# A change to a kernel

A Trainium2 kernel in raw Bass. Each change is traced through the code before it is run; then its result is given, and at the end why.

## The inputs

From the reference program:

~~~python
kernel_name = 'mk_decoder_postln_d1_seqx_r4_5f9bae'
~~~

The reference program's inputs, by name, type and shape:

~~~text
x: float32 [64, 128, 256]
ctx_512: float32 [64, 128, 128]
L0_attn_W_qkv: float32 [256, 768]
L0_attn_b_qkv: float32 [768]
L0_attn_W_out: float32 [256, 256]
L0_attn_b_out: float32 [256]
L0_xattn_Wq: float32 [256, 256]
L0_xattn_bq: float32 [256]
L0_xattn_Wk: float32 [128, 256]
L0_xattn_bk: float32 [256]
L0_xattn_Wv: float32 [128, 256]
L0_xattn_bv: float32 [256]
L0_xattn_Wo: float32 [256, 256]
L0_xattn_bo: float32 [256]
L0_ffn_gate_w: float32 [256, 64]
L0_ffn_shared_gate_w: float32 [256, 1]
L0_ffn_shared_gate_up_w: float32 [256, 1024]
L0_ffn_shared_down_w: float32 [512, 256]
L0_ffn_expert_gate_up_w: float32 [64, 256, 256]
L0_ffn_expert_down_w: float32 [64, 128, 256]
~~~

## The kernel

This version passes the check below. Parts that the changes do not touch are left out, as marked.

~~~python
from contextlib import ExitStack
import concourse.bass as bass
from concourse import mybir
F32 = mybir.dt.float32
BF16 = mybir.dt.bfloat16
I32 = mybir.dt.int32
U32 = mybir.dt.uint32
ALU = mybir.AluOpType
ACT = mybir.ActivationFunctionType
AX = mybir.AxisListType
P = 128
EPS = 1e-5
TOP_K = 8
CAPACITY = 128
HEADS = 16
A, B, Q, C = 0, 1, 2, 3
PEEL = 6
QUARTERS = 8
SHARED_JOBS = [("xT", A), ("ctxT", B), ("q", A), ("kx", B), ("k", A), ("vx", B), ("v", A),
               ("x1T", B), ("s", A), ("x2T", C), ("logits", C), ("gu0", C), ("qx", B), ("gu1", C),
               ("pT", A), ("gu2", C), ("gu3", C), ("pos", C), ("dn", C), ("y", A), ("yx", Q)]
N_SHARED = 3
assert len(SHARED_JOBS) % N_SHARED == 0
def decoder_layer(nc, x, ctx_in, W_qkv, b_qkv, W_out, b_out, Wq, bq, Wk, bk, Wv, bv, Wo, bo,
                  gate_w, shared_gate_w, shared_gate_up_w, shared_down_w,
                  expert_gate_up_w, expert_down_w, out):
    NSEQ, S, D = x.shape
    DC = ctx_in.shape[2]
    T = NSEQ * S
    PAIRS = NSEQ // 2
    E = gate_w.shape[1]
    FS = shared_down_w.shape[0]
    FB = FS // P
    DH = D // HEADS
    KB = D // P
    SCALE = 1.0 / DH ** 0.5
    ROW = D + E + 1
    assert S == P and D == 2 * P and DC == P and FB == 4 and E == 64 and PAIRS > PEEL
    assert expert_down_w.shape[1] == P
    x_pairs = x.rearrange("(n u) p d -> n p u d", u=2)
    ctx_pairs = ctx_in.rearrange("(n u) p d -> n p u d", u=2)
    slot_table = nc.dram_tensor("slot_table", [E * CAPACITY, ROW], F32, kind="Internal")
    slots_by_expert = slot_table[:, :].rearrange("(e c) f -> e c f", c=CAPACITY)
    slots_by_place = slot_table[:, :].rearrange("(e c) f -> c e f", c=CAPACITY)
    resid_table = nc.dram_tensor("resid_table", [T + CAPACITY, D], F32, kind="Internal")
    resid_table2 = nc.dram_tensor("resid_table2", [T + CAPACITY, D], F32, kind="Internal")
# ... lines 47 to 49 left out
    with es:
        def sb(name, shape, dt=F32):
            return es.enter_context(nc.sbuf_tensor(name, shape, dt))
        def psum(name):
            return es.enter_context(nc.psum_tensor(name, [P, 512], F32))
        def sem(name):
            return es.enter_context(nc.semaphore(name))
        RING = 4
        ident = sb("ident", [P, P])
        before = sb("before", [P, P], BF16)
# ... lines 60 to 69 left out
        zero_pair = sb("zero_pair", [P, 2, D])
        w_qk = sb("w_qk", [P, KB, 2 * D])
        w_v = sb("w_v", [P, KB, D])
        w_vT = sb("w_vT", [P, KB, D])
        w_out = sb("w_out", [P, KB, D])
        w_vo = sb("w_vo", [P, KB, D])
        w_q = sb("w_q", [P, KB, D])
        w_k = sb("w_k", [P, D])
        w_vx = sb("w_vx", [P, D])
        w_o = sb("w_o", [P, KB, D])
        w_gate = sb("w_gate", [P, KB, E + 1])
        w_gu = sb("w_gu", [P, KB, 2 * FS])
        w_dn = sb("w_dn", [P, FB, D])
        b_qk = sb("b_qk", [P, 4])
        b_v = sb("b_v", [P, KB])
        b_q = sb("b_q", [P, KB])
        b_q1 = sb("b_q1", [P, KB])
        b_qm = sb("b_qm", [P, 2, KB])
        b_k = sb("b_k", [P, KB])
        b_vx = sb("b_vx", [P, KB])
# ... lines 90 to 92 left out
        bout_rows = sb("bout_rows", [P, 2, D])
        x_in = [sb(f"x_in{i}", [P, 2, D]) for i in range(2)]
# ... lines 95 to 166 left out
        FT = 4
        f_in = [sb(f"f_in{i}", [P, FT, D]) for i in range(2)]
        f_in = [buffer[:] for buffer in f_in]
        f_in += [w_gu[:, i].rearrange("p (t d) -> p t d", t=FT) for i in range(KB)]
        f_in2 = [probsT_all[:, 2 * i:2 * i + 2].rearrange("p a n q -> p (a n q)")
                 .rearrange("p (t d) -> p t d", t=FT) for i in range(4)]
# ... lines 173 to 180 left out
        o_ps = psum("o_ps")
        shared_ps = [psum(f"shared_ps{i}") for i in range(N_SHARED)]
        bank_of = {job: shared_ps[i % N_SHARED] for i, (job, _) in enumerate(SHARED_JOBS)}
        done = {job: sem(f"{job}_done") for job, _ in SHARED_JOBS}
        drained = {job: sem(f"{job}_out") for job, _ in SHARED_JOBS}
        score_done = sem("score_done")
        max_done = sem("max_done")
        exp_done = sem("exp_done")
        probT_done = sem("probT_done")
        probT_out = sem("probT_out")
        recip_done, norm_done = sem("recip_done"), sem("norm_done")
        o_done = [sem(f"o_done{u}") for u in range(2)]
        o_out = [sem(f"o_out{u}") for u in range(2)]
        consts = sem("consts")
        carried = [sem("carried_pool"), sem("carried_vector")]
        pool_step = sem("pool_step")
        loaded_w = sem("loaded_w")
        tables_set, slots_filled = sem("tables_set"), sem("slots_filled")
        pre = sem("pre")
        pre_pe = sem("pre_pe")
        x_loaded = [sem(f"x_loaded{i}") for i in range(2)]
        ctx_loaded = [sem(f"ctx_loaded{i}") for i in range(2)]
        xb_done, x1b_done = sem("xb_done"), sem("x1b_done")
        s_max_done = sem("s_max_done")
        ve1_done, rstd1_done, ve2_done, rstd2_done = (sem(n) for n in ("ve1_done", "rstd1_done", "ve2_done", "rstd2_done"))
        s_rsum_done, st1_done, mv1_done, x1_done = (sem(n) for n in ("s_rsum_done", "st1_done", "mv1_done", "x1_done"))
        st2_done, mv2_done, x2_done = (sem(n) for n in ("st2_done", "mv2_done", "x2_done"))
        ex_done = sem("ex_done")
        gate_step = sem("gate_step")
        chosen_done, sg_done = (sem(n) for n in ("chosen_done", "sg_done"))
        place_step, slot_done = sem("place_step"), sem("slot_done")
        th_done = [sem(f"th_done{j}") for j in range(FB)]
# ... lines 213 to 224 left out
        def wait(eng, s, n):
            if not isinstance(n, int) or n > 0:
                eng.wait_ge(s, n)
        def carry_wait(eng):
            eng.sem_inc(carried[eng is nc.vector], 1)
        def ticks(eng, tick, lags, peel, unroll, total):
            for t in range(peel):
                tick(t, t)
            with eng.Fori(peel // unroll, total // unroll) as r:
                for u in range(unroll):
                    tick(r * unroll + u, u)
            for t in range(total, total + lags):
                tick(t, t)
        def on(t, lag, total=PAIRS):
            return not isinstance(t, int) or 0 <= t - lag < total
        def bank_free(pe, job, t):
            names = [n for n, _ in SHARED_JOBS]
            i, back = names.index(job), 0
            while True:
                i -= N_SHARED
                if i < 0:
                    i += len(names)
                    back += 1
                if isinstance(t, int) and t - back < 0:
                    return
                name, lag = SHARED_JOBS[i]
                if on(t - back, lag):
                    pe.wait_ge(drained[name], t - back - lag + 1)
                    return
        def half_count(n, i, inc=16):
            return n * (inc // 2) + (inc - i % 2 * (inc // 2))
        def lap(n, k, inc=16, ring=2 * RING):
            return n * (inc // ring) + (inc - k % ring * (inc // ring))
        def nth(n, q):
            return n * QUARTERS + (q + 1)
        def column(n):
            return bass.ds(n, 1)
        W_LOADS = 18
        FILLS = C
        F_STEPS = T // (P * FT)
        RESID_STORES = 2
        block = es.enter_context(nc.Block())
        @block.sync
        def _(sp):
            for dst, src in ((x_in[0][:], x_pairs[0]),):
                sp.dma_start(dst, src).then_inc(x_loaded[0], 16)
            with nc.allow_non_contiguous_dma(reason="bias vectors, once"):
                sp.dma_start(w_v[:], W_qkv[:, 2 * D:3 * D].rearrange("(k p) n -> p k n", p=P)).then_inc(loaded_w, 16)
                sp.dma_start(w_out[:], W_out.rearrange("(k p) n -> p k n", p=P)).then_inc(loaded_w, 16)
                sp.dma_start(w_qk[:], W_qkv[:, 0:2 * D].rearrange("(k p) n -> p k n", p=P)).then_inc(loaded_w, 16)
                sp.dma_start(b_qk[:], b_qkv[0:2 * D].rearrange("(m p) -> p m", p=P)).then_inc(loaded_w, 16)
                sp.dma_start(b_v[:], b_qkv[2 * D:3 * D].rearrange("(m p) -> p m", p=P)).then_inc(loaded_w, 16)
                sp.dma_start(bout_rows[:, 0, :], b_out.rearrange("(o n) -> o n", o=1).to_broadcast([P, D])).then_inc(loaded_w, 16)
                sp.dma_start(bout_rows[:, 1, :], bo.rearrange("(o n) -> o n", o=1).to_broadcast([P, D])).then_inc(loaded_w, 16)
                sp.dma_start(w_q[:], Wq.rearrange("(k p) n -> p k n", p=P)).then_inc(loaded_w, 16)
                sp.dma_start(w_k[:], Wk[:, :]).then_inc(loaded_w, 16)
                sp.dma_start(w_vx[:], Wv[:, :]).then_inc(loaded_w, 16)
                sp.dma_start(w_o[:], Wo.rearrange("(k p) n -> p k n", p=P)).then_inc(loaded_w, 16)
                sp.dma_start(b_q[:], bq.rearrange("(m p) -> p m", p=P)).then_inc(loaded_w, 16)
                sp.dma_start(b_k[:], bk.rearrange("(m p) -> p m", p=P)).then_inc(loaded_w, 16)
                sp.dma_start(b_vx[:], bv.rearrange("(m p) -> p m", p=P)).then_inc(loaded_w, 16)
                sp.dma_start(w_gate[:, :, 0:E], gate_w.rearrange("(k p) n -> p k n", p=P)).then_inc(loaded_w, 16)
                sp.dma_start(w_gate[:, :, E:E + 1], shared_gate_w.rearrange("(k p) n -> p k n", p=P)).then_inc(loaded_w, 16)
                sp.dma_start(w_gu[:], shared_gate_up_w.rearrange("(k p) n -> p k n", p=P)).then_inc(loaded_w, 16)
                sp.dma_start(w_dn[:], shared_down_w.rearrange("(k p) n -> p k n", p=P)).then_inc(loaded_w, 16)
            sp.wait_ge(consts, 1)
            sp.dma_start(resid_table[T:T + CAPACITY, :], spare_rows[:, 0:D]).then_inc(tables_set, 16)
            sp.dma_start(resid_table2[T:T + CAPACITY, :], spare_rows[:, 0:D]).then_inc(tables_set, 16)
            def tick(t, i):
                if on(t + 1, A):
                    wait(sp, done["xT"], t)
                    wait(sp, xb_done, t)
                    sp.dma_start(x_in[(i + 1) % 2][:], x_pairs[t + 1]).then_inc(x_loaded[(i + 1) % 2], 16)
                if isinstance(t, int) and t < FILLS:
                    part = slice(t * (E // FILLS), (t + 1) * (E // FILLS))
                    sp.dma_start(slots_by_place[:, part, :],
                                 spare_rows[:].unsqueeze(1).to_broadcast([P, E // FILLS, ROW])).then_inc(slots_filled, 16)
                if on(t, A):
                    wait(sp, done["ctxT"], t - 1)
                    sp.dma_start(ctx_sb[i % 2][:], ctx_pairs[t]).then_inc(ctx_loaded[i % 2], 16)
                if on(t, C):
                    c, ci = t - C, (i - C) % 2
                    sp.wait_ge(drained["dn"], c + 1)
                    sp.dma_start(resid_pairs2[c], zero_pair[:]).then_inc(resid_stored[ci], 16)
                    sp.dma_start(resid_pairs[c], z_sb[ci][:]).then_inc(resid_stored[ci], 16)
# ... lines 310 to 316 left out
            def load_weights(n, i):
                sp.dma_start(we_gu[i][:], expert_gate_up_w[n].rearrange("(k p) f -> p k f", p=P)).then_inc(expert_loaded[i], 16)
                sp.dma_start(we_dn[i][:], expert_down_w[n]).then_inc(expert_loaded[i], 16)
            def load_slots(n, i):
                sp.dma_start(xg[i][:], slots_by_expert[n]).then_inc(expert_loaded[i], 16)
# ... lines 322 to 337 left out
            def load_resid(n, i):
                sp.dma_start(f_in[i], f_tiles[n]).then_inc(f_loaded[i], 16)
                sp.dma_start(f_in2[i], f_tiles2[n]).then_inc(f_loaded[i], 16)
# ... lines 341 to 347 left out
        def _(pe):
            def transpose_pair(bank, tile, cols=KB):
                for kb in range(cols):
                    for u in range(2):
                        m = pe.transpose(bank[:, kb * 256 + u * P:kb * 256 + (u + 1) * P],
                                         tile[:, u, kb * P:(kb + 1) * P], ident[:])
                return m
            def project_T(bank, w, col, rhs, blocks=KB):
                for mb in range(2):
                    for kb in range(blocks):
                        lhsT = w[:, kb, col + mb * P:col + (mb + 1) * P] if blocks > 1 else w[:, mb * P:(mb + 1) * P]
                        m = pe.matmul(bank[:, mb * 256:(mb + 1) * 256], lhsT,
                                      rhs[:, kb, :] if blocks > 1 else rhs[:, :],
                                      start=(kb == 0), stop=(kb == blocks - 1))
                return m
            def project(bank, lhs, w, blocks=KB):
                for u in range(2):
                    for kb in range(blocks):
                        lhsT = lhs[:, kb, u * P:(u + 1) * P] if blocks > 1 else lhs[:, u * P:(u + 1) * P]
                        m = pe.matmul(bank[:, u * 256:(u + 1) * 256], lhsT,
                                      w[:, kb, :] if blocks > 1 else w[:, :],
                                      start=(kb == 0), stop=(kb == blocks - 1))
                return m
            pe.wait_ge(consts, 1)
            pe.wait_ge(loaded_w, 16 * W_LOADS)
            for kb in range(KB):
                for mb in range(2):
                    m = pe.transpose(shared_ps[0][:, mb * 256 + kb * P:mb * 256 + (kb + 1) * P],
                                     w_v[:, kb, mb * P:(mb + 1) * P], ident[:])
            m.then_inc(pre_pe, 1)
            pe.wait_ge(pre, 3)
            for mb in range(2):
                for kb in range(KB):
                    m = pe.matmul(shared_ps[1][:, mb * 256:(mb + 1) * 256], w_vT[:, kb, mb * P:(mb + 1) * P],
                                  w_out[:, kb, :], start=(kb == 0), stop=(kb == KB - 1))
            for n, w in ((0, w_out), (1, w_o)):
                for kb in range(KB):
                    m = pe.matmul(shared_ps[2][:, n * 256:(n + 1) * 256], bv_rows[:, n, kb, :], w[:, kb, :],
                                  start=(kb == 0), stop=(kb == KB - 1))
            m.then_inc(pre_pe, 1)
            pe.wait_ge(pre, 6)
            def scores(t, i, q):
                b, bi = t - Q, (i - Q) % 2
                u, g = q // 4, q % 4
                if q == 0:
                    pe.wait_ge(drained["qx"], b + 1)
                    pe.wait_ge(drained["kx"], b + 1)
                wait(pe, exp_done, nth(b, q - 2))
                rows = slice(32 * g, 32 * g + 32)
                for mb in range(2):
                    for par in range(2):
                        n = 2 * mb + par
                        m = pe.matmul(score_ps[q % 2][:, n * P:(n + 1) * P],
                                      qx[bi][rows, mb, par, u * P:(u + 1) * P],
                                      kx[bi][rows, mb, u * P:(u + 1) * P], start=True, stop=True)
                m.then_inc(score_done, 1)
            def turn_probs(t, i, q):
                b = t - Q
                pe.wait_ge(norm_done, nth(b, q))
                wait(pe, probT_out, nth(b, q - 2))
                for n in range(4):
                    m = pe.transpose(probT_ps[q % 2][:, n * P:(n + 1) * P], probs[q % 4][:, n, :], ident[:])
                m.then_inc(probT_done, 1)
            def weigh_values(t, i, u):
                b, bi = t - Q, (i - Q) % 2
                if u == 0:
                    pe.wait_ge(drained["vx"], b + 1)
                    wait(pe, o_out[1], b)
                else:
                    pe.wait_ge(o_out[0], b + 1)
                pe.wait_ge(probT_out, nth(b, 4 * u + 3))
                for mb in range(2):
                    for par in range(2):
                        for g in range(4):
                            m = pe.matmul(o_ps[32 * g:32 * g + 32, (2 * u + mb) * P:(2 * u + mb + 1) * P],
                                          vx[bi][:, u, 4 * mb + g, par, :], probsT[4 * u + g][:, 2 * mb + par, :],
                                          start=(par == 0), stop=(par == 1))
                m.then_inc(o_done[u], 1)
            def tick(t, i):
                a, b, c = t - A, t - B, t - C
                def job(name):
                    bank_free(pe, name, t)
                    return bank_of[name]
                def mlp(j):
                    bank = job(f"gu{j}")
                    for half in range(2):
                        for kb in range(KB):
                            m = pe.matmul(bank[:, half * 256:(half + 1) * 256],
                                          w_gu[:, kb, half * FS + j * P:half * FS + (j + 1) * P],
                                          x2T[:, kb, :], start=(kb == 0), stop=(kb == KB - 1))
                    m.then_inc(done[f"gu{j}"], 1)
                def quarter(turn, score):
                    if on(t, Q):
                        if turn is not None:
                            turn_probs(t, i, turn)
                        if score is not None:
                            scores(t, i, score)
                quarter(None, 0)
                if on(t, A):
                    bank = job("xT")
                    pe.wait_ge(x_loaded[i % 2], half_count(t, i))
                    transpose_pair(bank, x_in[i % 2]).then_inc(done["xT"], 1)
                if on(t, B):
                    bank = job("ctxT")
                    pe.wait_ge(ctx_loaded[(i - B) % 2], half_count(b, i - B))
                    for u in range(2):
                        m = pe.transpose(bank[:, u * P:(u + 1) * P], ctx_sb[(i - B) % 2][:, u, :], ident[:])
                    m.then_inc(done["ctxT"], 1)
                quarter(None, 1)
                if on(t, A):
                    bank = job("q")
                    pe.wait_ge(drained["xT"], a + 1)
                    project_T(bank, w_qk, 0, xT).then_inc(done["q"], 1)
                if on(t, B):
                    bank = job("kx")
                    pe.wait_ge(drained["ctxT"], b + 1)
                    project_T(bank, w_k, 0, ctxT, blocks=1).then_inc(done["kx"], 1)
                quarter(None, 2)
                if on(t, A):
                    bank = job("k")
                    project_T(bank, w_qk, D, xT).then_inc(done["k"], 1)
                quarter(0, 3)
                if on(t, B):
                    bank = job("vx")
                    project(bank, ctxT, w_vx, blocks=1).then_inc(done["vx"], 1)
                if on(t, A):
                    bank = job("v")
# ... lines 475 to 495 left out
                if on(t, C):
                    bank = job("logits")
                    pe.wait_ge(drained["x2T"], c + 1)
                    for u in range(2):
                        for kb in range(KB):
                            m = pe.matmul(bank[:, u * (E + 1):(u + 1) * (E + 1)], x2T[:, kb, u * P:(u + 1) * P],
                                          w_gate[:, kb, :], start=(kb == 0), stop=(kb == KB - 1))
                    m.then_inc(done["logits"], 1)
                    mlp(0)
                if on(t, B):
                    bank = job("qx")
                    pe.wait_ge(drained["x1T"], b + 1)
                    project_T(bank, w_q, 0, x1T).then_inc(done["qx"], 1)
                quarter(4, 7)
                if on(t, Q):
                    weigh_values(t, i, 0)
                if on(t, C):
                    mlp(1)
                quarter(5, None)
                if on(t, A):
                    bank = job("pT")
                    pe.wait_ge(drained["s"], a + 1)
                    for u in range(2):
                        m = pe.transpose(bank[:, u * P:(u + 1) * P], p_sb[:, u, :], ident[:])
                    m.then_inc(done["pT"], 1)
                if on(t, C):
                    mlp(2)
                quarter(6, None)
                if on(t, C):
                    mlp(3)
                quarter(7, None)
                if on(t, C):
                    bank = job("pos")
                    pe.wait_ge(chosen_done, c + 1)
                    pe.matmul(bank[:, 0:E], before[:], chosen_bf[:, 0, :], start=True, stop=True)
                    pe.matmul(bank[:, E:2 * E], before[:], chosen_bf[:, 1, :], start=True, stop=False)
                    pe.matmul(bank[:, E:2 * E], ones_bf[:], chosen_bf[:, 0, :], start=False, stop=True)
                    pe.matmul(bank[:, 2 * E:3 * E], ones_bf[:], chosen_bf[:, 0, :], start=True, stop=False)
                    pe.matmul(bank[:, 2 * E:3 * E], ones_bf[:], chosen_bf[:, 1, :], start=False, stop=True)\
                        .then_inc(done["pos"], 1)
                if on(t, Q):
                    weigh_values(t, i, 1)
                if on(t, C):
                    bank = job("dn")
                    pe.wait_ge(drained["gu3"], c + 1)
                    project(bank, h_sb, w_dn, blocks=FB).then_inc(done["dn"], 1)
                if on(t, A):
                    bank = job("y")
                    pe.wait_ge(drained["pT"], a + 1)
                    pe.wait_ge(drained["v"], a + 1)
                    for u in range(2):
                        m = pe.matmul(bank[:, u * 256:(u + 1) * 256], pT_sb[:, u, :], v_sb[:, u, :], start=True, stop=True)
                    m.then_inc(done["y"], 1)
                if on(t, Q):
                    bank = job("yx")
                    pe.wait_ge(o_out[1], t - Q + 1)
                    project(bank, oT_sb, w_o).then_inc(done["yx"], 1)
            ticks(pe, tick, C, PEEL, 2, PAIRS)
            for name, _ in SHARED_JOBS[-N_SHARED:]:
                pe.wait_ge(drained[name], PAIRS)
            def expert_tick(t, i):
# ... lines 557 to 572 left out
                    m.then_inc(egu_done, 1)
                if on(t, 2, E):
                    n, k = t - 2, (i - 2)
                    pe.wait_ge(eh_done, n + 1)
                    wait(pe, ey_done, n - 1)
                    pe.matmul(shared_ps[1 + k % 2][:, 0:D], eh[k % 2][:], we_dn[k % (2 * RING)][:],
                              start=True, stop=True).then_inc(edn_done, 1)
            ticks(pe, expert_tick, 2, 2 * RING, 2 * RING, E)
        @block.scalar
        def _(act):
            COPY, IDENT = ACT.Copy, ACT.Identity
            act.wait_ge(pre_pe, 1)
            act.activation(w_vT[:].rearrange("p k n -> p (k n)"), shared_ps[0][:, :], COPY).then_inc(pre, 1)
            def drain(name, dst, n, cols=512):
                act.wait_ge(done[name], n)
                act.activation(dst, bank_of[name][:, 0:cols], COPY).then_inc(drained[name], 1)
            def tick(t, i):
                a, b, q2, c = t - A, t - B, t - Q, t - C
                flat = "p k n -> p (k n)"
                def exp_quarter(q):
                    act.wait_ge(max_done, nth(q2, q))
                    wait(act, probT_done, nth(q2, q - 4))
                    for n in range(4):
                        m = act.activation(probs[q % 4][:, n, :], score_ps[q % 2][:, n * P:(n + 1) * P], ACT.Exp,
                                           bias=h_nmax[q % 4][:, n:n + 1], accum_out=h_sum[q % 4][:, n:n + 1])
                    m.then_inc(exp_done, 1)
                def drain_quarter(q):
                    act.wait_ge(probT_done, nth(q2, q))
                    wait(act, o_done[q // 4], q2)
                    act.activation(probsT[q].rearrange("p n q -> p (n q)"), probT_ps[q % 2][:, :], COPY)\
                        .then_inc(probT_out, 1)
                def drain_heads(u):
                    act.wait_ge(o_done[u], q2 + 1)
                    wait(act, done["yx"], q2)
                    act.activation(oT_sb[:, :, u * P:(u + 1) * P],
                                   o_ps[:, 2 * u * P:2 * (u + 1) * P].rearrange("p (k n) -> p k n", k=KB), COPY)\
                        .then_inc(o_out[u], 1)
                def tanh_gate(j):
                    act.wait_ge(done[f"gu{j}"], c + 1)
                    if j >= 2:
                        act.wait_ge(drained[f"gu{j - 2}"], c + 1)
                    else:
                        wait(act, drained[f"gu{j + 2}"], c)
                    act.activation(th[j % 2][:], bank_of[f"gu{j}"][:, 0:256], ACT.Tanh, scale=0.5).then_inc(th_done[j], 1)
                def quarter(exp, turned):
                    if on(t, Q):
                        if exp is not None:
                            exp_quarter(exp)
                        if turned is not None:
                            drain_quarter(turned)
# ... lines 623 to 627 left out
                if on(t, A):
                    act.wait_ge(done["q"], a + 1)
                    for mb in range(2):
                        m = act.activation(q_sb[:, mb, :], bank_of["q"][:, mb * 256:(mb + 1) * 256], IDENT,
                                           bias=b_q1[:, mb:mb + 1], scale=SCALE)
                    m.then_inc(drained["q"], 1)
                if on(t, B):
                    act.wait_ge(done["kx"], b + 1)
                    for mb in range(2):
                        m = act.activation(kx[(i - B) % 2][:, mb, :], bank_of["kx"][:, mb * 256:(mb + 1) * 256],
                                           IDENT, bias=b_k[:, mb:mb + 1])
                    m.then_inc(drained["kx"], 1)
                quarter(1, None)
# ... lines 641 to 673 left out
                if on(t, B):
                    act.wait_ge(done["qx"], b + 1)
                    for par in range(2):
                        for mb in range(2):
                            m = act.activation(qx[(i - B) % 2][:, mb, par, :], bank_of["qx"][:, mb * 256:(mb + 1) * 256],
                                               IDENT, bias=b_qm[:, par, mb:mb + 1], scale=par_mask[:, par:par + 1])
                    m.then_inc(drained["qx"], 1)
                quarter(6, 4)
# ... lines 682 to 686 left out
                if on(t, A):
                    drain("pT", pT_sb[:].rearrange(flat), a + 1, 256)
                if on(t, C):
                    tanh_gate(2)
# ... lines 691 to 697 left out
            def expert_tick(t, i):
                if on(t, 0, E):
                    act.wait_ge(xgT_done, t + 1)
                    wait(act, egu_done, t - 1)
                    act.activation(xgT[i % 2][:].rearrange("p k n -> p (k n)"), score_ps[i % 2][:, 0:256], COPY)\
                        .then_inc(xgT_out, 1)
                if on(t, 1, E):
                    n, k = t - 1, i - 1
                    act.wait_ge(egu_done, n + 1)
                    wait(act, eh_done, n - 1)
                    act.activation(eth[k % 2][:], probT_ps[k % 2][:, 0:P], ACT.Tanh, scale=0.5).then_inc(eth_done, 1)
            ticks(act, expert_tick, 2, 2 * RING, 2 * RING, E)
            out_tiles = out.rearrange("(n u) p f -> n p u f", u=FT)
            def finish(n, i):
                act.wait_ge(f_nb_done, n + 1)
                for u in range(FT):
                    m = act.activation(f_in[i][:, u, :], f_in[i][:, u, :], ACT.Identity, bias=f_nb[i % 2][:, u:u + 1],
                                       scale=f_rstd[i % 2][:, u:u + 1])
                m.then_inc(f_norm, 1)
                act.wait_ge(f_norm, n + 1)
                act.dma_start(out_tiles[n], f_in[i]).then_inc(f_stored[i], 16)
            with act.Fori(0, F_STEPS // 4) as r:
                for u in range(4):
                    finish(r * 4 + u, u)
            for i in range(4):
                act.wait_ge(f_stored[i], 16 * (F_STEPS // 4))
        @block.vector
        def _(dve):
            dve.wait_ge(loaded_w, 16 * W_LOADS)
            dve.wait_ge(consts, 1)
            for n, b in ((0, b_v), (1, b_vx)):
                for kb in range(KB):
                    m = dve.tensor_scalar(bv_rows[:, n, kb, :], bv_rows[:, n, kb, :], b[:, kb:kb + 1], None, ALU.add)
            m.then_inc(pre, 1)
            for par in range(2):
                dve.tensor_scalar(b_qm[:, par, :], b_q[:], par_mask[:, par:par + 1], None, ALU.mult)
            dve.tensor_scalar(b_q1[:], b_qk[:, 0:KB], SCALE, None, ALU.mult).then_inc(pre, 1)
            dve.wait_ge(pre_pe, 2)
            dve.tensor_copy(w_vo[:].rearrange("p k n -> p (k n)"), shared_ps[1][:, :]).then_inc(pre, 1)
            dve.tensor_tensor(bias_a[:], shared_ps[2][:, 0:D], bout_rows[:, 0, :], ALU.add).then_inc(pre, 1)
            dve.tensor_tensor(bias_x[:], shared_ps[2][:, D:2 * D], bout_rows[:, 1, :], ALU.add).then_inc(pre, 1)
            def tick(t, i):
                a, b, q2, c = t - A, t - B, t - Q, t - C
                def head_max(q):
                    dve.wait_ge(score_done, nth(q2, q))
                    wait(dve, exp_done, nth(q2, q - 4))
                    dve.tensor_reduce(h_nmax[q % 4][:], score_ps[q % 2][:, :].rearrange("p (n k) -> p n k", k=P), AX.X,
                                      ALU.max, negate=True).then_inc(max_done, 1)
                def head_recip(q):
                    dve.wait_ge(exp_done, nth(q2, q))
                    wait(dve, norm_done, nth(q2, q - 4))
                    dve.reciprocal(h_rsum[q % 4][:], h_sum[q % 4][:]).then_inc(recip_done, 1)
                def gated(j):
                    bank = bank_of[f"gu{j}"]
                    dve.wait_ge(th_done[j], c + 1)
                    dve.scalar_tensor_tensor(silu[j % 2][:], th[j % 2][:], 1.0, bank[:, 0:256], ALU.add, ALU.mult)\
                        .then_inc(silu_step, 1)
                    dve.wait_ge(silu_step, c * FB + (j + 1))
                    if j == 0:
                        wait(dve, done["dn"], c)
                    dve.scalar_tensor_tensor(h_sb[:, j, :], silu[j % 2][:], 0.5, bank[:, 256:512], ALU.mult, ALU.mult)\
                        .then_inc(drained[f"gu{j}"], 1)
                def statistics(r, st, mv, st_done, mv_done, n):
                    for u in range(2):
                        m = dve.bn_stats(st[:, u, :], r[:, u, :])
                    m.then_inc(st_done, 1)
                    dve.wait_ge(st_done, n + 1)
                    carry_wait(dve)
                    for u in range(2):
                        m = dve.bn_aggr(mv[:, u, :], st[:, u, :])
                    m.then_inc(mv_done, 1)
                def normalise(r, mv, rstd, dst, rstd_done, dst_done, n):
                    dve.wait_ge(rstd_done, n + 1)
                    for u in range(2):
                        m = dve.tensor_scalar(dst[:, u, 0:D], r[:, u, :], mv[:, u, 0:1], rstd[:, u:u + 1],
                                              ALU.subtract, ALU.mult)
                    m.then_inc(dst_done, 1)
                GATE = 10
                def router():
                    n = c * GATE
                    bank = bank_of["logits"][:, 0:2 * (E + 1)].rearrange("p (u e) -> p u e", u=2)
                    def per_seq(col):
                        return col[:].unsqueeze(2).to_broadcast([P, 2, E])
                    dve.wait_ge(done["logits"], c + 1)
                    dve.tensor_reduce(lg_max[:], bank[:, :, 0:E], AX.X, ALU.max).then_inc(gate_step, 1)
                    dve.wait_ge(gate_step, n + 1)
                    dve.tensor_scalar(lg[:, :, E:E + 1], bank[:, :, E:E + 1], -1.0, None, ALU.mult)
                    dve.tensor_tensor(lg[:, :, 0:E], bank[:, :, 0:E], per_seq(lg_max), ALU.subtract).then_inc(drained["logits"], 1)
                def router_weights(between):
                    n = c * GATE + 1
                    def per_seq(col):
                        return col[:].unsqueeze(2).to_broadcast([P, 2, E])
                    dve.wait_ge(ex_done, c + 1)
                    dve.tensor_reduce(z_sum[:], ex[:, :, 0:E], AX.X, ALU.add).then_inc(gate_step, 1)
# ... lines 792 to 812 left out
                    dve.tensor_scalar(chosen[:], marked[:], 0.0, None, ALU.is_lt).then_inc(gate_step, 1)
                    wait(dve, done["pos"], c)
                    dve.tensor_scalar(chosen_bf[:], marked[:], 0.0, None, ALU.is_lt).then_inc(chosen_done, 1)
                    dve.wait_ge(gate_step, n + 8)
# ... lines 817 to 821 left out
                PLACE = 5
                def places():
                    n = c * PLACE
                    bank = bank_of["pos"]
                    cnt = count[:].unsqueeze(1).to_broadcast([P, 2, E])
                    dve.wait_ge(done["pos"], c + 1)
                    wait(dve, drained["pos"], c)
                    dve.tensor_tensor(place[:], bank[:, 0:2 * E].rearrange("p (u e) -> p u e", u=2), cnt, ALU.add)\
                        .then_inc(place_step, 1)
                    dve.wait_ge(place_step, n + 1)
                    dve.scalar_tensor_tensor(kept[:], place[:], float(CAPACITY), chosen[:], ALU.is_lt, ALU.mult)\
                        .then_inc(place_step, 1)
                    dve.tensor_tensor(slot_key[:], slot_base[:].unsqueeze(1).to_broadcast([P, 2, E]), place[:],
                                      ALU.subtract).then_inc(place_step, 1)
                    dve.wait_ge(place_step, n + 3)
                    dve.tensor_tensor(key[:], slot_key[:], kept[:], ALU.mult).then_inc(place_step, 1)
                    dve.wait_ge(place_step, n + 4)
                    dve.tensor_tensor(count[:], bank[:, 2 * E:3 * E], count[:], ALU.add).then_inc(drained["pos"], 1)
                    for u in range(2):
                        m = dve.max(key8[:, u, :], key[:, u, :])
                    m.then_inc(place_step, 1)
                    dve.wait_ge(place_step, n + 5)
                    dve.tensor_scalar(slot_no[(i - C) % 2][:], key8[:], -1.0, float(T), ALU.mult, ALU.add).then_inc(slot_done, 1)
                def quarter(recip, top):
                    if on(t, Q):
                        if recip is not None:
                            head_recip(recip)
                        if top is not None:
                            head_max(top)
# ... lines 851 to 868 left out
                if on(t, C):
                    router()
                    gated(0)
                quarter(5, 7)
                if on(t, C):
                    router_weights(lambda: quarter(6, None))
                    gated(1)
                else:
                    quarter(6, None)
                quarter(7, None)
                if on(t, C):
                    gated(2)
                    gated(3)
                    places()
                if on(t, C):
                    dve.wait_ge(done["dn"], c + 1)
                    wait(dve, resid_stored[(i - C) % 2], half_count(c, i - C, RESID_STORES * 16) - RESID_STORES * 16)
                    dve.wait_ge(sg_done, c + 1)
                    for u in range(2):
                        m = dve.scalar_tensor_tensor(z_sb[(i - C) % 2][:, u, :], bank_of["dn"][:, u * D:(u + 1) * D],
                                                     sg[:, u:u + 1], x2[(i - C) % 2][:, u, 0:D], ALU.mult, ALU.add)
                    m.then_inc(drained["dn"], 1)
                if on(t, A):
                    dve.wait_ge(drained["s"], a + 1)
                    dve.reciprocal(s_rsum[:], s_sum[:]).then_inc(s_rsum_done, 1)
                    dve.wait_ge(done["y"], a + 1)
# ... lines 895 to 902 left out
                if on(t, Q):
                    dve.wait_ge(done["yx"], q2 + 1)
                    dve.tensor_tensor(r2[:].rearrange("p u d -> p (u d)"), bank_of["yx"][:, :],
                                      x1b[(i - Q) % 2][:].rearrange("p u d -> p (u d)"), ALU.add).then_inc(drained["yx"], 1)
                    dve.wait_ge(drained["yx"], q2 + 1)
                    statistics(r2, st2, mv2, st2_done, mv2_done, q2)
            ticks(dve, tick, C, PEEL, 2, PAIRS)
            def expert_tick(t, i):
# ... lines 911 to 919 left out
                if on(t, 2, E):
# ... lines 921 to 923 left out
                    dve.tensor_copy(ids[k][:], xg[k][:, ROW - 1:ROW])
                    dve.tensor_scalar(ey[k][:], shared_ps[1 + k % 2][:, 0:D], xg[k][:, column(n + D)], None,
                                      ALU.mult).then_inc(ey_done, 1)
            ticks(dve, expert_tick, 2, 2 * RING, 2 * RING, E)
# ... lines 928 to 945 left out
        def _(pool):
            steps = 0
            def step(instruction):
                nonlocal steps
                steps += 1
                instruction.then_inc(pool_step, 1)
                pool.wait_ge(pool_step, steps)
# ... lines 953 to 972 left out
            step(pool.memset(zero_pair[:], 0.0))
            step(pool.memset(ones_bf[:], 1.0))
            step(pool.memset(neg_half[:], -0.5))
            step(pool.memset(f_nh[:], -0.5))
            step(pool.memset(eps_col[:], EPS))
            step(pool.memset(count[:], 0.0))
            for v in vx:
                step(pool.memset(v[:], 0.0))
            step(pool.iota(base_i[:], pattern=[[-CAPACITY, E]], base=T, channel_multiplier=0))
            pool.tensor_copy(slot_base[:], base_i[:]).then_inc(consts, 1)
            slot_bound = pool.to_reg(E * CAPACITY - 1)
            row_bound = pool.to_reg(T + CAPACITY - 1)
            pool.wait_ge(pre, 6)
            def tick(t, i):
                a, b, q2, c = t - A, t - B, t - Q, t - C
                if on(t, A):
                    pool.wait_ge(x_loaded[i % 2], half_count(t, i))
                    wait(pool, drained["y"], a)
                    pool.tensor_tensor(xb[:], x_in[i % 2][:], bias_a[:].unsqueeze(1).to_broadcast([P, 2, D]), ALU.add)\
                        .then_inc(xb_done, 1)
                if on(t, B):
                    pool.wait_ge(x1_done, b + 1)
                    wait(pool, drained["yx"], b - 1)
                    pool.tensor_tensor(x1b[(i - B) % 2][:], x1[:], bias_x[:].unsqueeze(1).to_broadcast([P, 2, D]), ALU.add)\
                        .then_inc(x1b_done, 1)
                def scatter(ci, k):
                    for u in range(2):
                        pool.indirect_dma_start(slot_table[:, :], bass.IndirectOffsetOnAxis(ap=slot_no[ci % 2][:, u, k:k + 1], axis=0),
                                                send[ci % 2][:, u, :], None, bounds_check=slot_bound,
                                                oob_is_err=False).then_inc(scattered[ci % 2], 16)
                def normalise_quarter(q):
                    pool.wait_ge(recip_done, nth(q2, q))
                    pool.tensor_tensor(probs[q % 4][:], probs[q % 4][:],
                                       h_rsum[q % 4][:].unsqueeze(2).to_broadcast([P, 4, P]), ALU.mult).then_inc(norm_done, 1)
                if on(t, C + 1):
                    if isinstance(t, int) and t == C + 1:
                        pool.wait_ge(slots_filled, 16 * FILLS)
                    pool.wait_ge(slot_done, c)
                    carry_wait(pool)
                for k in range(TOP_K):
                    if on(t, Q):
                        normalise_quarter(k)
                    if on(t, C + 1):
                        scatter(i - C - 1, k)
                def rstd(mv, ve, r, mv_done, ve_done, rstd_done, n):
                    pool.wait_ge(mv_done, n + 1)
                    pool.tensor_tensor(ve[:], mv[:, :, 1], eps_col[:, 0:2], ALU.add).then_inc(ve_done, 1)
                    pool.wait_ge(ve_done, n + 1)
                    pool.tensor_tensor(r[:], ve[:], neg_half[:], ALU.pow).then_inc(rstd_done, 1)
                if on(t, A):
                    rstd(mv1, ve1, rstd1, mv1_done, ve1_done, rstd1_done, a)
                if on(t, Q):
                    rstd(mv2, ve2, rstd2, mv2_done, ve2_done, rstd2_done, q2)
# ... lines 1026 to 1029 left out
            def expert_tick(t, i):
                if on(t, 2, E):
                    n, k = t - 2, (i - 2) % (2 * RING)
                    pool.wait_ge(ey_done, n + 1)
                    wait(pool, added[k % 2], half_count(n, k) - 16)
                    carry_wait(pool)
                    pool.indirect_dma_start((resid_table, resid_table2)[k % 2][:, :],
                                            bass.IndirectOffsetOnAxis(ap=ids[k][:], axis=0),
                                            ey[k][:], None, bounds_check=row_bound,
                                            compute_op=ALU.add).then_inc(added[k % 2], 16)
            ticks(pool, expert_tick, 2, 2 * RING, 2 * RING, E)
            def final(t, i):
                if on(t, 0, F_STEPS):
                    k = i % 4
                    pool.wait_ge(f_loaded[k], lap(t, i, 32, 4))
                    pool.tensor_tensor(f_in[k], f_in[k], f_in2[k], ALU.add).then_inc(f_sum, 1)
                if on(t, 1, F_STEPS):
                    k = (i - 1) % 2
                    pool.wait_ge(f_mv_done, t)
                    pool.tensor_tensor(f_ve[k][:], f_mv[k][:, :, 1], eps_col[:], ALU.add).then_inc(f_ve_done, 1)
                    pool.wait_ge(f_ve_done, t)
                    wait(pool, f_norm, t - 2)
                    pool.tensor_tensor(f_rstd[k][:], f_ve[k][:], f_nh[:], ALU.pow).then_inc(f_rstd_done, 1)
            ticks(pool, final, 1, 4, 4, F_STEPS)
_INS = ['x', 'ctx_512', 'L0_attn_W_qkv', 'L0_attn_b_qkv', 'L0_attn_W_out', 'L0_attn_b_out', 'L0_xattn_Wq', 'L0_xattn_bq',
# ... lines 1055 to 1057 left out
_OUTS = [((64, 128, 256), 'float32')]
def kernel(**inputs):
# ... lines 1060 to 1065 left out
    for name in _INS:
        a = _np.ascontiguousarray(inputs[name])
        arrays[f"in_{name}_dram"] = a
        args.append(nc.dram_tensor(f"in_{name}_dram", a.shape, _mybir.dt.from_np(a.dtype), kind="ExternalInput").ap())
    for i, (shape, dtype) in enumerate(_OUTS):
        dt = _mybir.dt.from_np(_np.dtype(dtype))
        args.append(nc.dram_tensor(f"out_{i}_dram", shape, dt, kind="ExternalOutput").ap())
# ... lines 1073 to 1076 left out
~~~

## The check

Each version is built for the chip and then run in the instruction-level simulator with its race detector on. The run must end, and the outputs must be finite and agree with the reference within bounds. A version can fail by a data race, a semaphore race, a deadlock, NaN or inf, wrong values, a read of memory that it has not written, or a refusal by the build. The simulator fills memory that was never written with NaN and refuses most reads of bytes that still belong to an earlier tile.

## Change 1, to the kernel above

~~~diff
--- before.py
+++ after.py
@@ -18,7 +18,7 @@
 QUARTERS = 8
 SHARED_JOBS = [("xT", A), ("ctxT", B), ("q", A), ("kx", B), ("k", A), ("vx", B), ("v", A),
                ("x1T", B), ("s", A), ("x2T", C), ("logits", C), ("gu0", C), ("qx", B), ("gu1", C),
-               ("pT", A), ("gu2", C), ("gu3", C), ("pos", C), ("dn", C), ("y", A), ("yx", Q)]
+               ("pT", A), ("gu2", C), ("pos", C), ("gu3", C), ("dn", C), ("y", A), ("yx", Q)]
 N_SHARED = 3
 assert len(SHARED_JOBS) % N_SHARED == 0
 def decoder_layer(nc, x, ctx_in, W_qkv, b_qkv, W_out, b_out, Wq, bq, Wk, bk, Wv, bv, Wo, bo,
@@ -194,9 +194,10 @@
         consts = sem("consts")
         carried = [sem("carried_pool"), sem("carried_vector")]
         pool_step = sem("pool_step")
-        loaded_w = sem("loaded_w")
+        loaded_w = [sem(f"loaded_w{group}") for group in range(3)]
         tables_set, slots_filled = sem("tables_set"), sem("slots_filled")
         pre = sem("pre")
+        bv_rows_done, w_vT_done = sem("bv_rows_done"), sem("w_vT_done")
         pre_pe = sem("pre_pe")
         x_loaded = [sem(f"x_loaded{i}") for i in range(2)]
         ctx_loaded = [sem(f"ctx_loaded{i}") for i in range(2)]
@@ -259,34 +260,41 @@
             return n * QUARTERS + (q + 1)
         def column(n):
             return bass.ds(n, 1)
-        W_LOADS = 18
+        W_LOADS = (5, 5, 8)
         FILLS = C
         F_STEPS = T // (P * FT)
         RESID_STORES = 2
         block = es.enter_context(nc.Block())
         @block.sync
         def _(sp):
-            for dst, src in ((x_in[0][:], x_pairs[0]),):
-                sp.dma_start(dst, src).then_inc(x_loaded[0], 16)
+            sp.dma_start(x_in[0][:], x_pairs[0]).then_inc(x_loaded[0], 16)
+            def load(group, dst, src):
+                sp.dma_start(dst, src).then_inc(loaded_w[group], 16)
+            def rows(w):
+                return w.rearrange("(k p) n -> p k n", p=P)
+            def columns(bias):
+                return bias.rearrange("(m p) -> p m", p=P)
+            def repeated(bias):
+                return bias.rearrange("(o n) -> o n", o=1).to_broadcast([P, D])
             with nc.allow_non_contiguous_dma(reason="bias vectors, once"):
-                sp.dma_start(w_v[:], W_qkv[:, 2 * D:3 * D].rearrange("(k p) n -> p k n", p=P)).then_inc(loaded_w, 16)
-                sp.dma_start(w_out[:], W_out.rearrange("(k p) n -> p k n", p=P)).then_inc(loaded_w, 16)
-                sp.dma_start(w_qk[:], W_qkv[:, 0:2 * D].rearrange("(k p) n -> p k n", p=P)).then_inc(loaded_w, 16)
-                sp.dma_start(b_qk[:], b_qkv[0:2 * D].rearrange("(m p) -> p m", p=P)).then_inc(loaded_w, 16)
-                sp.dma_start(b_v[:], b_qkv[2 * D:3 * D].rearrange("(m p) -> p m", p=P)).then_inc(loaded_w, 16)
-                sp.dma_start(bout_rows[:, 0, :], b_out.rearrange("(o n) -> o n", o=1).to_broadcast([P, D])).then_inc(loaded_w, 16)
-                sp.dma_start(bout_rows[:, 1, :], bo.rearrange("(o n) -> o n", o=1).to_broadcast([P, D])).then_inc(loaded_w, 16)
-                sp.dma_start(w_q[:], Wq.rearrange("(k p) n -> p k n", p=P)).then_inc(loaded_w, 16)
-                sp.dma_start(w_k[:], Wk[:, :]).then_inc(loaded_w, 16)
-                sp.dma_start(w_vx[:], Wv[:, :]).then_inc(loaded_w, 16)
-                sp.dma_start(w_o[:], Wo.rearrange("(k p) n -> p k n", p=P)).then_inc(loaded_w, 16)
-                sp.dma_start(b_q[:], bq.rearrange("(m p) -> p m", p=P)).then_inc(loaded_w, 16)
-                sp.dma_start(b_k[:], bk.rearrange("(m p) -> p m", p=P)).then_inc(loaded_w, 16)
-                sp.dma_start(b_vx[:], bv.rearrange("(m p) -> p m", p=P)).then_inc(loaded_w, 16)
-                sp.dma_start(w_gate[:, :, 0:E], gate_w.rearrange("(k p) n -> p k n", p=P)).then_inc(loaded_w, 16)
-                sp.dma_start(w_gate[:, :, E:E + 1], shared_gate_w.rearrange("(k p) n -> p k n", p=P)).then_inc(loaded_w, 16)
-                sp.dma_start(w_gu[:], shared_gate_up_w.rearrange("(k p) n -> p k n", p=P)).then_inc(loaded_w, 16)
-                sp.dma_start(w_dn[:], shared_down_w.rearrange("(k p) n -> p k n", p=P)).then_inc(loaded_w, 16)
+                load(0, w_v[:], rows(W_qkv[:, 2 * D:3 * D]))
+                load(0, b_v[:], columns(b_qkv[2 * D:3 * D]))
+                load(0, b_vx[:], columns(bv))
+                load(0, w_out[:], rows(W_out))
+                load(0, w_o[:], rows(Wo))
+                load(1, w_qk[:], rows(W_qkv[:, 0:2 * D]))
+                load(1, b_qk[:], columns(b_qkv[0:2 * D]))
+                load(1, b_q[:], columns(bq))
+                load(1, bout_rows[:, 0, :], repeated(b_out))
+                load(1, bout_rows[:, 1, :], repeated(bo))
+                load(2, w_k[:], Wk[:, :])
+                load(2, w_vx[:], Wv[:, :])
+                load(2, b_k[:], columns(bk))
+                load(2, w_q[:], rows(Wq))
+                load(2, w_gate[:, :, 0:E], rows(gate_w))
+                load(2, w_gate[:, :, E:E + 1], rows(shared_gate_w))
+                load(2, w_gu[:], rows(shared_gate_up_w))
+                load(2, w_dn[:], rows(shared_down_w))
             sp.wait_ge(consts, 1)
             sp.dma_start(resid_table[T:T + CAPACITY, :], spare_rows[:, 0:D]).then_inc(tables_set, 16)
             sp.dma_start(resid_table2[T:T + CAPACITY, :], spare_rows[:, 0:D]).then_inc(tables_set, 16)
@@ -369,13 +377,14 @@
                                       start=(kb == 0), stop=(kb == blocks - 1))
                 return m
             pe.wait_ge(consts, 1)
-            pe.wait_ge(loaded_w, 16 * W_LOADS)
+            pe.wait_ge(loaded_w[0], 16 * W_LOADS[0])
             for kb in range(KB):
                 for mb in range(2):
                     m = pe.transpose(shared_ps[0][:, mb * 256 + kb * P:mb * 256 + (kb + 1) * P],
                                      w_v[:, kb, mb * P:(mb + 1) * P], ident[:])
             m.then_inc(pre_pe, 1)
-            pe.wait_ge(pre, 3)
+            pe.wait_ge(bv_rows_done, 1)
+            pe.wait_ge(w_vT_done, 1)
             for mb in range(2):
                 for kb in range(KB):
                     m = pe.matmul(shared_ps[1][:, mb * 256:(mb + 1) * 256], w_vT[:, kb, mb * P:(mb + 1) * P],
@@ -385,7 +394,8 @@
                     m = pe.matmul(shared_ps[2][:, n * 256:(n + 1) * 256], bv_rows[:, n, kb, :], w[:, kb, :],
                                   start=(kb == 0), stop=(kb == KB - 1))
             m.then_inc(pre_pe, 1)
-            pe.wait_ge(pre, 6)
+            pe.wait_ge(pre, 4)
+            pe.wait_ge(loaded_w[1], 16 * W_LOADS[1])
             def scores(t, i, q):
                 b, bi = t - Q, (i - Q) % 2
                 u, g = q // 4, q % 4
@@ -448,6 +458,8 @@
                     pe.wait_ge(x_loaded[i % 2], half_count(t, i))
                     transpose_pair(bank, x_in[i % 2]).then_inc(done["xT"], 1)
                 if on(t, B):
+                    if isinstance(t, int) and t == B:
+                        pe.wait_ge(loaded_w[2], 16 * W_LOADS[2])
                     bank = job("ctxT")
                     pe.wait_ge(ctx_loaded[(i - B) % 2], half_count(b, i - B))
                     for u in range(2):
@@ -521,9 +533,6 @@
                 if on(t, C):
                     mlp(2)
                 quarter(6, None)
-                if on(t, C):
-                    mlp(3)
-                quarter(7, None)
                 if on(t, C):
                     bank = job("pos")
                     pe.wait_ge(chosen_done, c + 1)
@@ -533,6 +542,9 @@
                     pe.matmul(bank[:, 2 * E:3 * E], ones_bf[:], chosen_bf[:, 0, :], start=True, stop=False)
                     pe.matmul(bank[:, 2 * E:3 * E], ones_bf[:], chosen_bf[:, 1, :], start=False, stop=True)\
                         .then_inc(done["pos"], 1)
+                if on(t, C):
+                    mlp(3)
+                quarter(7, None)
                 if on(t, Q):
                     weigh_values(t, i, 1)
                 if on(t, C):
@@ -582,7 +594,7 @@
         def _(act):
             COPY, IDENT = ACT.Copy, ACT.Identity
             act.wait_ge(pre_pe, 1)
-            act.activation(w_vT[:].rearrange("p k n -> p (k n)"), shared_ps[0][:, :], COPY).then_inc(pre, 1)
+            act.activation(w_vT[:].rearrange("p k n -> p (k n)"), shared_ps[0][:, :], COPY).then_inc(w_vT_done, 1)
             def drain(name, dst, n, cols=512):
                 act.wait_ge(done[name], n)
                 act.activation(dst, bank_of[name][:, 0:cols], COPY).then_inc(drained[name], 1)
@@ -723,12 +735,13 @@
                 act.wait_ge(f_stored[i], 16 * (F_STEPS // 4))
         @block.vector
         def _(dve):
-            dve.wait_ge(loaded_w, 16 * W_LOADS)
+            dve.wait_ge(loaded_w[0], 16 * W_LOADS[0])
             dve.wait_ge(consts, 1)
             for n, b in ((0, b_v), (1, b_vx)):
                 for kb in range(KB):
                     m = dve.tensor_scalar(bv_rows[:, n, kb, :], bv_rows[:, n, kb, :], b[:, kb:kb + 1], None, ALU.add)
-            m.then_inc(pre, 1)
+            m.then_inc(bv_rows_done, 1)
+            dve.wait_ge(loaded_w[1], 16 * W_LOADS[1])
             for par in range(2):
                 dve.tensor_scalar(b_qm[:, par, :], b_q[:], par_mask[:, par:par + 1], None, ALU.mult)
             dve.tensor_scalar(b_q1[:], b_qk[:, 0:KB], SCALE, None, ALU.mult).then_inc(pre, 1)
@@ -878,8 +891,8 @@
                 quarter(7, None)
                 if on(t, C):
                     gated(2)
+                    places()
                     gated(3)
-                    places()
                 if on(t, C):
                     dve.wait_ge(done["dn"], c + 1)
                     wait(dve, resid_stored[(i - C) % 2], half_count(c, i - C, RESID_STORES * 16) - RESID_STORES * 16)
@@ -982,7 +995,7 @@
             pool.tensor_copy(slot_base[:], base_i[:]).then_inc(consts, 1)
             slot_bound = pool.to_reg(E * CAPACITY - 1)
             row_bound = pool.to_reg(T + CAPACITY - 1)
-            pool.wait_ge(pre, 6)
+            pool.wait_ge(pre, 4)
             def tick(t, i):
                 a, b, q2, c = t - A, t - B, t - Q, t - C
                 if on(t, A):
~~~

### Trace

1. The diff in order.
- `SHARED_JOBS`: `pos` and `gu3` trade places. Indices become `pos` 16 (bank 1) and `gu3` 17 (bank 2).
- `loaded_w` becomes three semaphores. New: `bv_rows_done` and `w_vT_done`.
- `W_LOADS = (5, 5, 8)`, with the loads reordered into groups.
- PE prologue: group 0 wait, two new waits for `pre` 3, then `pre` 4 and group 1.
- PE tick: group 2 wait at `t == B`.
- PE tick: `pos` is issued before `mlp(3)` and `quarter(7, None)`.
- ACT: the `w_vT` copy increments `w_vT_done`.
- DVE prologue: group waits, `bv_rows_done`.
- DVE tick: `places()` comes before `gated(3)`.
- Pool: `pre` 4.

2. Do the group sizes match the loads? Group 0: `w_v`, `b_v`, `b_vx`, `w_out`, `w_o` = 5, final value 80. Group 1: `w_qk`, `b_qk`, `b_q`, two `bout_rows` = 5, final value 80. Group 2: `w_k`, `w_vx`, `b_k`, `w_q`, two `w_gate` parts, `w_gu`, `w_dn` = 8, final value 128. All 18 earlier loads remain. Each wait asks for the full sum, so no partial increment of a later DMA can satisfy it early, which is the hazard the Trainium skill's DMA page describes for shared semaphores.

3. Who reads each group before waiting? PE transposes `w_v` after group 0, and `w_out` and `w_o` are in group 0 too. `w_o` is read again in `yx`, later. `w_qk` is first read in job `q` at t=0, after `pe.wait_ge(loaded_w[1], 80)`. DVE reads `b_v` and `b_vx` after group 0. It reads `b_q`, `b_qk` and `bout_rows` after `dve.wait_ge(loaded_w[1], ...)`, which precedes the `b_qm` loop and both bias adds.

4. Group 2: `w_k` is read in `kx`, `w_vx` in `vx`, `w_q` in `qx`, all lag B=1. The first tick with on(t, B) is t=1, an integer in the peel of 6. There the wait stands before `ctxT`, hence before all three. `w_gate`, `w_gu` and `w_dn` are first read at t=3, on the same PE queue. Does ACT read `b_k` unguarded? Its `act.wait_ge(done["kx"], b + 1)` needs a PE matmul issued after the group 2 wait, so the bias has landed. `b_qm` and `b_q1` are reached through `done["qx"]` and `done["q"]`, behind `pre` 4.

5. Can `pre` reach 4? The increments left are `b_q1`, `w_vo`, `bias_a`, `bias_x`: exactly 4, all DVE, and the only waits are PE and Pool for 4. The last two DVE increments need `pre_pe` 2. PE gives that after `bv_rows_done` 1 and `w_vT_done` 1. DVE gives the first after group 0 and `consts`; ACT gives the second after `pre_pe` 1. DVE now sits at group 1 only after `bv_rows_done`, and SP issues group 1 without waiting. No cycle. The dropped wait for `b_q1` at PE's `pre` 3 guarded nothing that those matmuls read.

6. Prologue PSUM: bank 0 is read by the ACT copy, then rewritten by `xT` at t=0 after PE waited `w_vT_done`. Banks 1 and 2 are read by DVE and rewritten after `pre` 4, the final increment coming from the last reader. Ordered.

7. Bank rotation with the new list. `pos` (16) follows index 13, `gu1`. `gu3` (17) follows 14, `pT`. `y` (19) follows `pos`. `yx` (20) follows `gu3`. `dn` (18) still follows `gu2` (15). The three last jobs are unchanged, so next-tick predecessors of `xT`, `ctxT` and `q` are as before. The loop in `bank_free` relies on PE issuing in list order: PE now issues mlp(2), `pos`, mlp(3), `dn`, `y`, `yx`. That matches the list.

8. Is the `drained` of each new predecessor the last access of its bank? `drained["pos"]` rides on the `count` add, after the `place` read, which `place_step` n+1 has awaited. For `gu1` and `gu3`, ACT's tanh read precedes `th_done[j]`, and the second DVE read carries `drained`. `drained["pT"]` is ACT's copy. So no two engines meet in a bank.

9. Possible deadlock: PE at `pos` in tick t=3 (c=0) waits `drained["gu1"]` 1 and `chosen_done` 1. DVE reaches both through `router_weights` and `gated(1)`. The interposed `quarter(6, None)` waits `exp_done` for quarter 6, which asks for max 6 and `probT_done` for turn 2, issued by PE earlier. `gated(1)` needs `th_done[1]`, from `done["gu1"]` (issued) and `drained["gu3"]` at c=0, skipped. Parts of ACT and of `router_weights` are left out, but PE already turned quarter 6 before this point. No printed wait needs mlp(3) or turn 7.

10. DVE onward: `quarter(7, None)` needs exp 7, resting on turn 3. `gated(2)` needs `done["gu2"]`, issued before `pos`, and the ACT drain of `pT`. `places()` waits `done["pos"]` 1: PE's `pos` now precedes mlp(3), so it does not need `gated(3)`. Then mlp(3) needs `drained["pT"]` and tanh 3 needs `drained["gu1"]`, both met. Turn 7 needs `norm_done` 7, from recip 7 before `gated(2)`, and `probT_out` 5. `dn` waits `drained["gu3"]`, given before DVE waits `done["dn"]`. `y` waits `drained["pos"]`, given earlier still. The chain closes without a cycle.

11. Middle trip t=10, c=7: `y` waits `drained["pos"]` ≥ 8, `yx` waits `drained["gu3"]` ≥ 8, and tanh 1 waits `drained["gu3"]` ≥ 7. All are issued in the matching tick. In the tail, t=PAIRS to PAIRS+2, `pT` is off, so mlp(3)'s search falls back to `gu0` (11), lag C, drained by `gated(0)` earlier. `pos` finds `gu1`. Good.

12. Does anything lean on `pos` coming last? `x2T` is rewritten in the next tick. ACT waited `done["gu3"]` in `tanh_gate(3)` the tick before, and DVE waited `th_done[3]`, so mlp(3)'s reads are finished whichever engine drains it. `chosen_bf` is rewritten after `done["pos"]`, the last of its readers. Entering the expert phase, PE waits `drained["dn"]`; in DVE's order that follows `drained["pos"]`, and `dn` itself waited `drained["gu3"]`, so banks 1 and 2 are free.

13. Moving `places()` over `gated(3)`: in SBUF one writes `place`, `kept`, `slot_key`, `key`, `key8`, `count`, `slot_no` and also reads `chosen` and `slot_base`; the other touches `silu[1]`, `th[1]`, `h_sb`. They are disjoint. `silu_step` still runs c*4+1..4 in order j=0..3, and `place_step` still runs n+1..n+5. `slot_done` comes sooner, but the send data come from code before both. `silu[1]` is rewritten behind `th_done[3]`, which follows `drained["gu1"]`.

14. PSUM flags: each `pos` group starts with `start=True` and finishes before the next opens. A bank-wide clear of bits therefore hurts no open group, as the Trainium skill's PSUM page frames it. `gu3` has its bank alone until drained.

15. Semaphores grow by four; the named ones are short of the 256 on the core, of which some are reserved. No SBUF growth.

16. Weighing: no fault found on the printed lines. The riskiest new access is the write of `y` into bank 1 after `pos`, closed by `drained["pos"]` on the `count` add. Next is `b_k` on ACT, closed by `done["kx"]` behind the `t == B` wait. The forecast is a pass, with some doubt for lines left out.

Verdict before the run: it passes the check (chance of passing: 92 in 100).

### Result

The version passed the check.

## Why change 1 passed

A near version failed with a semaphore race:

~~~text
SemaphoreRace: PE (I-449) waits for semaphore $162 pre >= 1, which can be met by DVE (I-3989) (incremented it to 1) and also by Activation (I-2732) (incremented it to 2): on hardware the wait may pass after either.
~~~

From that version to this one:

~~~diff
--- before.py
+++ after.py
@@ -198,5 +198,5 @@
         tables_set, slots_filled = sem("tables_set"), sem("slots_filled")
         pre = sem("pre")
-        bv_rows_done = sem("bv_rows_done")
+        bv_rows_done, w_vT_done = sem("bv_rows_done"), sem("w_vT_done")
         pre_pe = sem("pre_pe")
         x_loaded = [sem(f"x_loaded{i}") for i in range(2)]
@@ -385,5 +385,5 @@
             m.then_inc(pre_pe, 1)
             pe.wait_ge(bv_rows_done, 1)
-            pe.wait_ge(pre, 1)
+            pe.wait_ge(w_vT_done, 1)
             for mb in range(2):
                 for kb in range(KB):
@@ -395,5 +395,5 @@
                                   start=(kb == 0), stop=(kb == KB - 1))
             m.then_inc(pre_pe, 1)
-            pe.wait_ge(pre, 5)
+            pe.wait_ge(pre, 4)
             pe.wait_ge(loaded_w[1], 16 * W_LOADS[1])
             def scores(t, i, q):
@@ -595,5 +595,5 @@
             COPY, IDENT = ACT.Copy, ACT.Identity
             act.wait_ge(pre_pe, 1)
-            act.activation(w_vT[:].rearrange("p k n -> p (k n)"), shared_ps[0][:, :], COPY).then_inc(pre, 1)
+            act.activation(w_vT[:].rearrange("p k n -> p (k n)"), shared_ps[0][:, :], COPY).then_inc(w_vT_done, 1)
             def drain(name, dst, n, cols=512):
                 act.wait_ge(done[name], n)
@@ -996,5 +996,5 @@
             slot_bound = pool.to_reg(E * CAPACITY - 1)
             row_bound = pool.to_reg(T + CAPACITY - 1)
-            pool.wait_ge(pre, 5)
+            pool.wait_ge(pre, 4)
             def tick(t, i):
                 a, b, q2, c = t - A, t - B, t - Q, t - C
~~~

The easiest place to break was the prologue handshake. PE may read `w_vT` only after ACT's copy out of `shared_ps[0]`. Here that copy alone increments `w_vT_done`, and PE waits `pe.wait_ge(w_vT_done, 1)`.

In the near version the copy incremented `pre`, and PE waited `pe.wait_ge(pre, 1)`. DVE's `b_q1` instruction also increments `pre`. It needs only group 0, `consts`, and group 1, not ACT. The message says so: DVE "incremented it to 1" and Activation "incremented it to 2". PE could therefore start its matmuls before the copy had finished. `bv_rows_done` does not order ACT.

The kernel before the change shared `pre` as well, but waited for 3. Only three increments (`w_vT`, `bv_rows`, `b_q1`) could arrive before `pre_pe` reached 2, so all three were needed in any order. Moving `bv_rows` out and asking for 1 of the remaining two lost that. The passing version leaves four increments of `pre`, all DVE, and both waits ask for 4.

The rule, from the message and the code: a wait below the full sum of equal increments that are ordered neither with each other nor after the wait does not show which one ran.

The swap of `pos` and `gu3` holds because PE's issue order matches the list. DVE now runs `places()` before `gated(3)`, the order in which PE issues their matmuls; no printed wait shows that the old DVE order would have failed.

The trace in hindsight. The forecast was right. Step 5 decided it: four increments of `pre`, "all DVE", with `bv_rows_done` and `w_vT_done` each having one incrementer. The same step has a wrong count: "The last two DVE increments need `pre_pe` 2". Three do: `w_vo`, `bias_a` and `bias_x` all follow `dve.wait_ge(pre_pe, 2)`. The conclusion is unaffected. Steps 7, 9 and 10 recount correctly for the new bank order. Step 9 leaned partly on left-out lines of ACT and `router_weights`, step 12 on the unprinted call of `tanh_gate(3)`, step 13 on unprinted code for the send data, and step 15 on a total not fully printed. The pass settles the doubt over deadlock in the simulator; a run on a chip is not run.

To carry over. When a prologue counter shared by two engines is split or its threshold lowered, list every increment that can arrive before each wait. If the wait asks for fewer than all of them, check that the one it is meant for cannot be replaced by another engine's.
